# A change to a kernel

A Trainium2 kernel in Tile for eight cores. Each change is traced through the code before it is run; then its result is given, and at the end why.

## The inputs

From the reference program:

~~~python
kernel_name = 'mk_metaformer_d1_conv_nhwc256_r2_9c6d52'
~~~

The reference program's inputs, by name, type and shape, before any split over the cores:

~~~text
x: bfloat16 [1, 256, 64, 128]
L0_conv_protein_pair: bfloat16 [1, 256, 256, 64]
L0_conv_compound_pair: bfloat16 [1, 64, 64, 64]
L0_conv_z_mask: bfloat16 [1, 256, 64, 1]
L0_conv_ln_w: bfloat16 [128]
L0_conv_ln_b: bfloat16 [128]
L0_conv_lnc_w: bfloat16 [64]
L0_conv_lnc_b: bfloat16 [64]
L0_conv_gate_w: bfloat16 [128, 64]
L0_conv_gate_b: bfloat16 [64]
L0_conv_lin_w: bfloat16 [128, 64]
L0_conv_lin_b: bfloat16 [64]
L0_conv_eg_w: bfloat16 [128, 128]
L0_conv_eg_b: bfloat16 [128]
L0_conv_as_w: bfloat16 [64, 128]
L0_conv_as_b: bfloat16 [128]
L0_ffn_Wr: bfloat16 [128, 8]
L0_ffn_br: bfloat16 [8]
L0_ffn_ln_g: bfloat16 [8, 128]
L0_ffn_ln_b: bfloat16 [8, 128]
L0_ffn_W1: bfloat16 [8, 128, 512]
L0_ffn_b1: bfloat16 [8, 512]
L0_ffn_W2: bfloat16 [8, 512, 128]
L0_ffn_b2: bfloat16 [8, 128]
~~~

## The kernel

This version passes the check below.

~~~python
import concourse.bass as bass
import concourse.tile as tile
from concourse import mybir
from concourse.masks import make_identity
BF = mybir.dt.bfloat16
F32 = mybir.dt.float32
AF = mybir.ActivationFunctionType
OP = mybir.AluOpType
AX = mybir.AxisListType
CORES = ("core_a", "core_b", "hbm")
GROUPS = [list(range(8))]
I32 = mybir.dt.int32
C0 = 0.25
CAP = 64
def input_shard_spec():
    return {
        "x": (None, None, CORES, None),
        "L0_conv_z_mask": (None, None, CORES, None),
        "L0_conv_protein_pair": (None, None, None, CORES),
        "L0_conv_compound_pair": (None, None, None, CORES),
    }
def bc(ap, shape):
    return ap.to_broadcast(shape)
def kernel(tc, ins, outs):
    nc = tc.nc
    V, S, G, T, Y = nc.vector, nc.scalar, nc.gpsimd, nc.tensor, nc.sync
    out = outs[0]
    p = "L0_conv_"
    f = "L0_ffn_"
    ins = {k: v[tuple(slice(None) for _ in v.shape)] for k, v in ins.items()}
    x = ins["x"][0].rearrange("(h p) j d -> h p j d", p=128)
    with (
        tc.sbuf_pool(name="cst", bufs=1) as cst,
        tc.sbuf_pool(name="wk", bufs=2) as wk,
        tc.sbuf_pool(name="hb", bufs=3) as hb,
        tc.psum_pool(name="ps", bufs=2) as ps,
        tc.tile_pool(name="dr", bufs=1, space=bass.MemoryType.DRAM) as dr,
    ):
        xs = cst.tile([128, 2, 8, 128], BF, name="xs")
        pp = wk.tile([128, 2, 256, 8], BF, tag="pb", name="pp")
        w1r = wk.tile([128, 8, 512], BF, tag="pb", name="w1r")
        w2 = cst.tile([128, 8, 4, 128], BF, name="w2")
        vz = cst.tile([2, 128], BF, name="vz")
        wcat = cst.tile([128, 256], BF, name="wcat")
        bcat = cst.tile([1, 256], BF, name="bcat")
        msk = cst.tile([128, 2, 8], BF, name="msk")
        wr = cst.tile([128, 8], BF, name="wr")
        br = cst.tile([1, 8], BF, name="br")
        cp = cst.tile([64, 64, 8], BF, name="cp")
        vrow = cst.tile([18, 128], BF, name="vrow")
        asw = cst.tile([64, 128], BF, name="asw")
        asb = cst.tile([1, 128], BF, name="asb")
        b1 = cst.tile([1, 8, 512], BF, name="b1")
        b2d = cst.tile([128, 4, 128], BF, name="b2d")
        ident = cst.tile([128, 128], BF, name="ident")
        make_identity(nc, ident[:])
        G.dma_start(out=bcat[:, 0:64], in_=ins[p + "gate_b"].unsqueeze(0))
        G.dma_start(out=bcat[:, 64:192], in_=ins[p + "eg_b"].unsqueeze(0))
        G.dma_start(out=bcat[:, 192:256], in_=ins[p + "lin_b"].unsqueeze(0))
        G.dma_start(out=msk[:], in_=ins[p + "z_mask"][0].rearrange("(h p) j o -> p h (j o)", p=128))
        for h in range(2):
            Y.dma_start(out=xs[:, h], in_=x[h])
        S.dma_start(out=vz[0:1, :], in_=ins[p + "ln_w"].unsqueeze(0))
        S.dma_start(out=vz[1:2, :], in_=ins[p + "ln_b"].unsqueeze(0))
        S.dma_start(out=wcat[:, 0:64], in_=ins[p + "gate_w"])
        S.dma_start(out=wcat[:, 64:192], in_=ins[p + "eg_w"])
        S.dma_start(out=wcat[:, 192:256], in_=ins[p + "lin_w"])
        S.dma_start(out=wr[:], in_=ins[f + "Wr"])
        for h in range(2):
            Y.dma_start(out=pp[:, h], in_=ins[p + "protein_pair"][0, 128 * h:128 * h + 128])
        Y.dma_start(out=cp[:], in_=ins[p + "compound_pair"][0])
        Y.dma_start(out=w1r[:], in_=ins[f + "W1"].rearrange("e d h -> d e h"))
        Y.dma_start(out=w2[:].rearrange("k e c d -> k e (c d)"), in_=ins[f + "W2"].rearrange("e (k c) d -> k e (c d)", c=4))
        Y.dma_start(out=vrow[0:8, :], in_=ins[f + "ln_g"])
        Y.dma_start(out=vrow[8:16, :], in_=ins[f + "ln_b"])
        for k in range(2):
            Y.dma_start(out=vrow[16:17, 64 * k:64 * k + 64], in_=ins[p + "lnc_w"].unsqueeze(0))
            Y.dma_start(out=vrow[17:18, 64 * k:64 * k + 64], in_=ins[p + "lnc_b"].unsqueeze(0))
        Y.dma_start(out=asw[:], in_=ins[p + "as_w"])
        Y.dma_start(out=asb[:], in_=ins[p + "as_b"].unsqueeze(0))
        Y.dma_start(out=br[:], in_=ins[f + "br"].unsqueeze(0))
        Y.dma_start(out=b1[:].rearrange("p e h -> p (e h)"), in_=ins[f + "b1"].rearrange("e h -> (e h)").unsqueeze(0))
        S.preload_act_table(AF.Gelu)
        orow = cst.tile([1, 2, 128], BF, name="orow")
        V.memset(orow[:, 0], 1.0 / (128 * C0))
        V.memset(orow[:, 1], 1.0)
        c0 = cst.tile([128, 1], F32, name="c0")
        V.memset(c0[:], C0)
        ones = cst.tile([128, 128], BF, name="ones")
        G.memset(ones[:], 1.0)
        mh = cst.tile([128, 16], F32, name="mh")
        G.tensor_scalar(out=mh[:], in0=msk[:].rearrange("p h j -> p (h j)"), scalar1=0.5, scalar2=0.0, op0=OP.mult, op1=OP.add)
        mhx = cst.tile([128, 16, 64], BF, name="mhx")
        G.tensor_copy(out=mhx[:], in_=bc(mh[:].unsqueeze(2), [128, 16, 64]))
        G.memset(b2d[:], 0.0)
        for t in range(4):
            o = 64 * (t % 2) + 8 * t
            Y.dma_start(out=b2d[o:o + 8, t, :], in_=ins[f + "b2"])
        tag = cst.tile([128, 8, 8], I32, name="tag")
        G.iota(tag[:], pattern=[[0, 8], [-1, 8]], base=7, channel_multiplier=0)
        it = cst.tile([128, 64], F32, name="it")
        G.iota(it[:], pattern=[[1, 64]], base=-256, channel_multiplier=0, allow_small_or_imprecise_dtypes=True)
        islot = cst.tile([128, 64, 8], BF, name="islot")
        G.tensor_copy(out=islot[:], in_=bc(it[:].unsqueeze(2), [128, 64, 8]))
        pslot = cst.tile([128, 1], F32, name="pslot")
        for k in range(2):
            G.iota(pslot[64 * k:64 * k + 64, :], pattern=[[0, 1]], base=-256, channel_multiplier=1, allow_small_or_imprecise_dtypes=True)
        tri = cst.tile([128, 128], BF, name="tri")
        G.memset(tri[:], 1.0)
        G.affine_select(out=tri[:], in_=tri[:], pattern=[[1, 128]], compare_op=OP.is_gt, fill=0.0, base=0, channel_multiplier=-1)
        cpT = cst.tile([128, 4, 2, 64], BF, name="cpT")
        G.memset(cpT[:], 0.0)
        asd = cst.tile([128, 2, 128], BF, name="asd")
        G.memset(asd[:], 0.0)
        def tp_tile():
            return ps.tile([128, 1024], BF, tag="tp", name="tp")
        def tpf_tile():
            return ps.tile([128, 512], F32, tag="tp", name="tpf")
        def mm_tile():
            return ps.tile([128, 1024], F32, tag="mm", name="mm")
        def y_tile(dt=F32):
            return ps.tile([128, 512 if dt == F32 else 1024], dt, tag="y", name="y")
        def ln_chain(s, n, nt, specs, rs, nm):
            w = nt * len(specs)
            me, mo, qe, qo = s[:, :, 1], s[:, :, 4], s[:, :, 2], s[:, :, 5]
            d = wk.tile([128, nt], F32, tag=f"d{nt}", name="d")
            q = wk.tile([128, nt], F32, tag=f"q{nt}", name="q")
            v = wk.tile([128, w], F32, tag=f"v{w}", name="v")
            a = wk.tile([128, w], F32, tag=f"a{w}", name="a")
            L = []
            TT = lambda o, i0, i1, op: L.append(lambda: V.tensor_tensor(out=o, in0=i0, in1=i1, op=op))
            TS = lambda o, i0, s1, s2, op0, op1=OP.bypass: L.append(lambda: V.tensor_scalar(out=o, in0=i0, scalar1=s1, scalar2=s2, op0=op0, **({} if s2 is None else {"op1": op1})))
            ST = lambda o, i0, sc, i1, op0, op1: L.append(lambda: V.scalar_tensor_tensor(out=o, in0=i0, scalar=sc, in1=i1, op0=op0, op1=op1))
            TT(d[:], me, mo, OP.subtract)
            TT(q[:], qe, qo, OP.add)
            for k, (mul, eps) in enumerate(specs):
                sl = slice(nt * k, nt * k + nt)
                ST(v[:, sl], d[:], 0.25 * mul, d[:], OP.mult, OP.mult)
                TS(a[:, sl], q[:], mul / n, eps, OP.mult, OP.add)
            if nm is not None:
                TT(nm, me, mo, OP.add)
            TT(v[:], v[:], a[:], OP.add)
            if nm is not None:
                TS(nm, nm, -0.5, None, OP.mult)
            TS(rs.bitcast(I32), v[:].bitcast(I32), -0.5, float(0x5F3759DF), OP.mult, OP.add)
            TT(v[:], v[:], rs, OP.mult)
            ST(a[:], v[:], 0.5, rs, OP.mult, OP.mult)
            ST(rs, a[:], -1.5, rs, OP.add, OP.mult)
            ST(v[:], a[:], -1.5, v[:], OP.add, OP.mult)
            ST(a[:], v[:], 0.5, rs, OP.mult, OP.mult)
            ST(rs, a[:], -1.5, rs, OP.add, OP.mult)
            return L
        def run(*lists):
            lists = [list(l) for l in lists]
            while any(lists):
                for l in lists:
                    if l:
                        l.pop(0)()
        def fold_mat(eng, g, s, nm):
            mt = cst.tile([128, 128], BF, name=nm)
            eng.tensor_scalar(out=mt[:], in0=ident[:], scalar1=g, scalar2=s, op0=OP.mult, op1=OP.add)
            return mt
        st = cst.tile([128, 16, 6], F32, name="st")
        send1 = [cst.tile([128, 8, 8, 8], BF, name=f"send1_{h}") for h in range(2)]
        recv1 = [cst.tile([128, 8, 8, 8], BF, name=f"recv1_{h}") for h in range(2)]
        send2 = [cst.tile([128, 8, 8, 8], BF, name=f"send2_{h}") for h in range(2)]
        recv2 = [cst.tile([128, 8, 8, 8], BF, name=f"recv2_{h}") for h in range(2)]
        gm = cst.tile([128, 2, 8, 128], BF, name="gm")
        ppT = cst.tile([128, 8, 2, 256], BF, name="ppT")
        w1 = cst.tile([128, 8, 512], BF, name="w1")
        wz = cst.tile([128, 256], BF, name="wz")
        csb = cst.tile([128, 16], F32, name="csb")
        lgx = cst.tile([128, 2, 8, 8], F32, name="lgx")
        asb4 = cst.tile([1, 512], BF, name="asb4")
        asbc = cst.tile([128, 128], BF, name="asbc")
        flat = lambda t: t[:].rearrange("p r a b -> p r (a b)")
        with (
            tc.collective(replica_groups=GROUPS, shared_outs=[t[:] for t in recv1 + recv2], sems=4) as cc,
            tc.manual_schedule(engines={mybir.EngineType.PE}),
        ):
            def send(k, dst, src):
                return cc.remote_dma_broadcast_einops(flat(dst), flat(src), remote_sem=cc.sems[k], rearrange="R p S f -> S p R f")
            vt = tp_tile()
            T.transpose(vt[:, 0:2], vz[:], ident[0:2, 0:2])
            vec = cst.tile([128, 2], F32, name="vecz")
            S.copy(out=vec[:], in_=vt[:, 0:2])
            sg = cst.tile([128, 2], F32, name="sgz")
            S.activation(out=sg[:, 0:1], in_=vec[:, 0:1], func=AF.Identity, scale=-1.0 / 128)
            S.activation(out=sg[:, 1:2], in_=vec[:, 1:2], func=AF.Identity, scale=1.0 / (128 * C0), bias=sg[:, 0:1])
            mz = cst.tile([128, 128], BF, name="mz")
            S.activation(out=mz[:], in_=ident[:], func=AF.Identity, scale=vec[:, 0:1], bias=sg[:, 1:2])
            rr, nms = [], []
            for h in range(2):
                for j in range(8):
                    V.bn_stats(out=st[:, h * 8 + j], in_=xs[:, h, j])
                nm = wk.tile([128, 8], F32, tag="nm8", name="nm")
                r = wk.tile([128, 8], F32, tag="r8", name="r")
                run(ln_chain(st[:, h * 8:h * 8 + 8], 128, 8, [(1.0 + 1e-5, 1e-11)], r[:], nm[:]))
                rr.append(r)
                nms.append(nm)
            xrs = []
            for h in range(2):
                xt = y_tile(BF)
                for j in range(8):
                    T.transpose(xt[:, 128 * j:128 * j + 128], xs[:, h, j], ident[:])
                xr = wk.tile([128, 1024], BF, tag="xr", name="xr")
                S.copy(out=xr[:], in_=xt[:])
                xrs.append(xr)
            m = mm_tile()
            T.matmul(m[:, 0:256], mz[:], wcat[:], start=True, stop=False)
            T.matmul(m[:, 0:256], orow[:, 0], bcat[:], start=False, stop=True)
            S.copy(out=wz[:], in_=m[:, 0:256])
            def pair_T(c):
                pt = y_tile(BF)
                ptv = pt[:].rearrange("p (c k i) -> p c k i", c=2, k=2)
                for k in range(2):
                    for kh in range(2):
                        for ih in range(2):
                            T.transpose(ptv[:, k, kh, 128 * ih:128 * ih + 128], pp[:, ih, 128 * kh:128 * kh + 128, c + k], ident[:])
                S.copy(out=ppT[:, c], in_=ptv[:, 0])
                V.tensor_copy(out=ppT[:, c + 1], in_=ptv[:, 1])
            pair_T(0)
            xTs = []
            def normalise(h):
                xh = wk.tile([128, 8, 128], BF, tag="xh", name="xh")
                for j in range(8):
                    (G if j in (2, 4, 7) else V).tensor_scalar(out=xh[:, j], in0=xs[:, h, j], scalar1=nms[h][:, j:j + 1], scalar2=rr[h][:, j:j + 1], op0=OP.add, op1=OP.mult)
                xt = tp_tile()
                xT = wk.tile([128, 1024], BF, tag="xT", name="xT")
                for j in range(8):
                    T.transpose(xt[:, 128 * j:128 * j + 128], xh[:, j], ident[:])
                S.activation(out=xT[:, 0:512], in_=xt[:, 0:512], func=AF.Identity, bias=c0[:], scale=1.0)
                V.tensor_scalar(out=xT[:, 512:1024], in0=xt[:, 512:1024], scalar1=C0, scalar2=None, op0=OP.add)
                xTs.append(xT)
            def gates_mm(h):
                ab = wk.tile([128, 8, 64], BF, tag="ab", name="ab")
                te = wk.tile([128, 8, 192], BF, tag="te", name="te")
                for q in range(2):
                    m = mm_tile()
                    mv = m[:].rearrange("p (t c) -> p t c", t=4)
                    for k in range(4):
                        j = 4 * q + k
                        T.matmul(mv[:, k], xTs[h][:, 128 * j:128 * j + 128], wz[:], start=True, stop=True)
                    js = slice(4 * q, 4 * q + 4)
                    S.activation(out=te[:, js], in_=mv[:, :, 0:192], func=AF.Tanh, scale=0.5)
                    V.scalar_tensor_tensor(out=ab[:, js], in0=te[:, js, 0:64], scalar=1.0, in1=mhx[:, 8 * h + 4 * q:8 * h + 4 * q + 4], op0=OP.add, op1=OP.mult)
                    V.tensor_tensor(out=send1[h][:, :, js, :].rearrange("p s j c -> p j s c"), in0=ab[:, js].rearrange("p j (s c) -> p j s c", s=8),
                                    in1=mv[:, :, 192:256].rearrange("p j (s c) -> p j s c", s=8), op=OP.mult)
                inc1.append(send(h, recv1[h], send1[h]))
                for j in range(8):
                    G.tensor_scalar(out=gm[:, h, j], in0=te[:, j, 64:192], scalar1=1.0, scalar2=mh[:, h * 8 + j:h * 8 + j + 1], op0=OP.add, op1=OP.mult)
            inc1 = []
            normalise(0)
            gates_mm(0)
            normalise(1)
            gates_mm(1)
            for h in range(2):
                cc.wait_inc(cc.sems[h], inc1[h], acquire=[recv1[h][:]])
            ct = y_tile(BF)
            for c in range(8):
                q, k = divmod(c, 2)
                T.transpose(ct[64 * k:64 * k + 64, 64 * q:64 * q + 64], cp[:, :, c], ident[0:64, 0:64])
            for k in range(2):
                V.tensor_copy(out=cpT[64 * k:64 * k + 64, :, k, :], in_=ct[64 * k:64 * k + 64, 0:256].rearrange("p (q j) -> p q j", q=4))
            for c in range(2, 8, 2):
                pair_T(c)
            vt = y_tile(BF)
            T.transpose(vt[:, 0:18], vrow[:], ident[0:18, 0:18])
            vec = cst.tile([128, 18], F32, name="vece")
            V.tensor_copy(out=vec[:], in_=vt[:, 0:18])
            sge = cst.tile([128, 8], F32, name="sge")
            se = cst.tile([128, 8], F32, name="se")
            V.tensor_scalar(out=sge[:], in0=vec[:, 0:8], scalar1=-1.0 / 128, scalar2=None, op0=OP.mult)
            V.scalar_tensor_tensor(out=se[:], in0=vec[:, 8:16], scalar=1.0 / (128 * C0), in1=sge[:], op0=OP.mult, op1=OP.add)
            mc = cst.tile([64, 128], BF, name="mc")
            lb = cst.tile([64, 128], BF, name="lb")
            for k in range(2):
                V.tensor_scalar(out=mc[:, 64 * k:64 * k + 64], in0=ident[0:64, 0:64], scalar1=-1.0 / 64, scalar2=vec[0:64, 16:17], op0=OP.add, op1=OP.mult)
            V.tensor_scalar(out=lb[:], in0=ones[0:64, :], scalar1=vec[0:64, 17:18], scalar2=None, op0=OP.mult)
            mes = [fold_mat(G, vec[:, e:e + 1], se[:, e:e + 1], f"me{e}") for e in range(8)]
            m = y_tile()
            for h in range(2):
                for j in range(8):
                    T.matmul(m[:, 64 * h + 8 * j:64 * h + 8 * j + 8], xrs[h][:, 128 * j:128 * j + 128], wr[:], start=True, stop=True)
            T.matmul(m[:, 128:136], ones[:], wr[:], start=True, stop=True)
            T.matmul(m[:, 136:144], orow[:, 1], br[:], start=True, stop=True)
            V.tensor_copy(out=lgx[:].rearrange("p h j e -> p (h j e)"), in_=m[:, 0:128])
            V.tensor_copy(out=csb[:], in_=m[:, 128:144])
            inc2 = []
            for ih in range(2):
                if ih == 1:
                    m = y_tile()
                    T.matmul(m[:, 0:128], mc[:], asw[:], start=True, stop=True)
                    T.matmul(m[:, 128:256], lb[:], asw[:], start=True, stop=False)
                    T.matmul(m[:, 128:256], orow[:, 1], asb[:], start=False, stop=True)
                    for k in range(2):
                        sl = slice(64 * k, 64 * k + 64)
                        S.copy(out=asd[sl, k], in_=m[sl, 0:128])
                    S.copy(out=asbc[:], in_=m[:, 128:256])
                    V.tensor_copy(out=asb4[:].rearrange("p (k d) -> p k d", k=4), in_=bc(m[0:1, 128:256].unsqueeze(1), [1, 4, 128]))
                at = tp_tile()
                for c in range(8):
                    q, k = divmod(c, 2)
                    T.transpose(at[64 * k:64 * k + 64, 128 * q:128 * q + 128],
                                recv1[ih][:, :, :, c].rearrange("p r j -> p (r j)"), ident[:])
                abT = wk.tile([128, 4, 128], BF, tag="abT", name="abT")
                S.copy(out=abT[:], in_=at[:, 0:512].rearrange("p (q i) -> p q i", q=4))
                bl = mm_tile()
                bv = bl[:, 0:512].rearrange("p (c j) -> p c j", c=8)
                for c in range(8):
                    for kh in range(2):
                        T.matmul(bv[:, c], ppT[:, c, kh, 128 * ih:128 * ih + 128],
                                 recv1[kh][:, :, :, c].rearrange("p r j -> p (r j)"), start=(c == 0 and kh == 0), stop=False, skip_group_check=True)
                for q in range(4):
                    last = T.matmul(bv[:, 2 * q:2 * q + 2], abT[:, q], cpT[:, q], start=False, stop=(q == 3), skip_group_check=True)
                src = bl[:, 0:512].rearrange("p (c r j) -> p r j c", c=8, r=8)
                V.tensor_copy(out=send2[ih][:, 0:4], in_=src[:, 0:4])
                S.copy(out=send2[ih][:, 4:8], in_=src[:, 4:8])
                inc2.append(send(2 + ih, recv2[ih], send2[ih]))
            for ih in range(2):
                cc.wait_inc(cc.sems[2 + ih], inc2[ih], acquire=[recv2[ih][:]])
        tt = cst.tile([128, 16, 128], F32, name="tt")
        xf = cst.tile([128, 16, 128], BF, name="xf")
        sel = cst.tile([128, 16, 8], BF, name="sel")
        pw = cst.tile([128, 4, 64], BF, name="pw")
        cmax = cst.tile([128, 4], BF, name="cmax")
        fin = cst.tile([128, 16, 128], BF, name="fin")
        st2 = cst.tile([128, 16, 6], F32, name="st2")
        st3 = cst.tile([128, 16, 6], F32, name="st3")
        rows = [dr.tile([64, 128], BF, name=f"rows{g}") for g in range(4)]
        xcs, pwts, mys = {}, {}, {}
        class unit:
            def __init__(self, t0, nt):
                self.t0, self.nt = t0, nt
                self.h, self.j0 = divmod(t0, 8)
                self.s2, self.s3 = st2[:, t0:t0 + nt], st3[:, t0:t0 + nt]
                w = lambda sh, tag, dt=F32: wk.tile([128] + sh, dt, tag=f"{tag}{nt}", name=tag)
                self.r, self.nm, self.r2, self.nr = w([nt], "r"), w([nt], "nm"), w([2 * nt], "r2"), w([nt], "nr")
                self.bl = w([nt, 64], "bl", BF)
                big = lambda t4, t8: wk.tile([128, nt, 128], BF, tag=t4 if nt == 4 else t8, name=t4)
                self.cu, self.cv, self.cT = big("cu4", "xh"), big("cv4", "xr"), big("cT4", "xT")
                self.lg, self.l2, self.mx, self.ms = w([nt, 8], "lg"), w([nt, 8], "l2"), w([nt, 8], "mx"), w([nt], "ms")
                self.ti = w([nt, 8], "ti", I32)
                self.m = {}
            def bn(self):
                return [lambda k=k: V.bn_stats(out=self.s2[:, k], in_=recv2[self.h][:, :, self.j0 + k, :]) for k in range(self.nt)]
            def c1(self):
                return ln_chain(self.s2, 64, self.nt, [(1.0, 1e-5)], self.r[:], None)
            def blc(self, k0, eng):
                (S.copy if eng is S else eng.tensor_copy)(out=self.bl[:, k0:k0 + 4].rearrange("p j (d c) -> p j d c", d=8),
                                                          in_=recv2[self.h][:, :, self.j0 + k0:self.j0 + k0 + 4, :].rearrange("p d j c -> p j d c"))
            def scaled(self):
                G.tensor_tensor(out=self.bl[:].rearrange("p j (d c) -> p j d c", d=8), in0=recv2[self.h][:, :, self.j0:self.j0 + 4, :].rearrange("p d j c -> p j d c"),
                                in1=bc(self.r[:].unsqueeze(2).unsqueeze(3), [128, 4, 8, 8]), op=OP.mult)
            def umb(self, ptile):
                m = self.m[0] = ptile()
                for k in range(2):
                    T.matmul(m[:, 256 * k:256 * k + 256], self.bT[:, 128 * k:128 * k + 128], asd[:].rearrange("p a b -> p (a b)"), start=(k == 0), stop=False, skip_group_check=True)
                T.matmul(m[:, 0:512], orow[:, 1], asb4[:], start=False, stop=True, skip_group_check=True)
            def tr(self, k0):
                bt = tp_tile()
                for k in range(2):
                    T.transpose(bt[:, 128 * k:128 * k + 128], self.bl[:, k0 + 2 * k:k0 + 2 * k + 2].rearrange("p a b -> p (a b)"), ident[:])
                self.bT = wk.tile([128, 256], BF, tag="bT", name="bT")
                S.copy(out=self.bT[:], in_=bt[:, 0:256])
            def um(self, k0, ptile):
                m = self.m[k0] = ptile()
                for k in range(2):
                    T.matmul(m[:, 256 * k:256 * k + 256], self.bT[:, 128 * k:128 * k + 128], asd[:].rearrange("p a b -> p (a b)"), start=True, stop=True)
            def cus(self, k0):
                m = self.m[k0]
                return [lambda k=k: V.scalar_tensor_tensor(out=self.cu[:, k0 + k], in0=m[:, 128 * k:128 * k + 128], scalar=self.r[:, k0 + k:k0 + k + 1], in1=asbc[:], op0=OP.mult, op1=OP.add)
                        for k in range(4)]
            def cvs(self, k0, e0, e1, cu=None):
                j = self.j0 + k0
                cu = self.cu[:, k0:k0 + 4] if cu is None else cu
                V.tensor_tensor(out=self.cv[:, k0:k0 + 4], in0=cu, in1=gm[:, self.h, j:j + 4], op=OP.mult)
                for k, eng in ((2, e1), (0, e0)):
                    eng.tensor_tensor(out=tt[:, self.t0 + k0 + k:self.t0 + k0 + k + 2], in0=self.cv[:, k0 + k:k0 + k + 2], in1=xs[:, self.h, j + k:j + k + 2], op=OP.add)
            def s3s(self, k0):
                return [lambda k=k: V.bn_stats(out=self.s3[:, k0 + k], in_=tt[:, self.t0 + k0 + k]) for k in range(4)]
            def c2(self):
                sh = [128, self.nt, 8]
                L = ln_chain(self.s3, 128, self.nt, [(1.0 + 1e-5, 1e-10), (1.0, 1e-5)], self.r2[:], self.nm[:])
                return L[:-2] + [lambda: V.tensor_tensor(out=self.l2[:], in0=bc(self.nm[:].unsqueeze(2), sh), in1=bc(csb[:, 0:8].unsqueeze(1), sh), op=OP.mult)] + L[-2:-1] + [
                    lambda: V.tensor_tensor(out=self.lg[:], in0=self.l2[:], in1=lgx[:, self.h, self.j0:self.j0 + self.nt], op=OP.add)] + L[-1:]
            def ct(self, k0, eng):
                ctp = tp_tile()
                for k in range(4):
                    T.transpose(ctp[:, 128 * k:128 * k + 128], self.cv[:, k0 + k], ident[:])
                (S.copy if eng is S else eng.tensor_copy)(out=self.cT[:, k0:k0 + 4], in_=ctp[:, 0:512].rearrange("p (k d) -> p k d", k=4))
            def mls(self, ptile):
                self.ml = ptile()
                for k in range(self.nt):
                    T.matmul(self.ml[:, 8 * k:8 * k + 8], self.cT[:, k], wr[:], start=True, stop=True)
            def nrs(self):
                V.tensor_tensor(out=self.nr[:], in0=self.nm[:], in1=self.r2[:, 0:self.nt], op=OP.mult)
            def xfs(self, engs):
                for k, eng in enumerate(engs):
                    o, i_ = xf[:, self.t0 + k], tt[:, self.t0 + k]
                    if eng is S:
                        S.activation(out=o, in_=i_, func=AF.Identity, scale=self.r2[:, k:k + 1], bias=self.nr[:, k:k + 1])
                    else:
                        eng.tensor_scalar(out=o, in0=i_, scalar1=self.nm[:, k:k + 1], scalar2=self.r2[:, k:k + 1], op0=OP.add, op1=OP.mult)
            def lgs(self):
                nt, lg, sh = self.nt, self.lg, [128, self.nt, 8]
                return [lambda: V.tensor_tensor(out=lg[:], in0=self.ml[:, 0:8 * nt].rearrange("p (j e) -> p j e", j=nt), in1=lg[:], op=OP.add),
                        lambda: V.tensor_tensor(out=lg[:], in0=lg[:], in1=bc(self.r2[:, nt:2 * nt].unsqueeze(2), sh), op=OP.mult),
                        lambda: V.tensor_tensor(out=lg[:], in0=lg[:], in1=bc(csb[:, 8:16].unsqueeze(1), sh), op=OP.add)]
            def top(self):
                nt, lg, ti, mx, sh = self.nt, self.lg, self.ti, self.mx, [128, self.nt, 8]
                lgi = lg[:].bitcast(I32)
                self.sl = sel[:, self.t0:self.t0 + nt]
                return [lambda: V.tensor_scalar(out=ti[:], in0=lgi, scalar1=31, scalar2=7, op0=OP.arith_shift_right, op1=OP.bitwise_and),
                        lambda: V.tensor_tensor(out=ti[:], in0=ti[:], in1=tag[:, 0:nt], op=OP.bitwise_xor),
                        lambda: V.scalar_tensor_tensor(out=lgi, in0=lgi, scalar=-8, in1=ti[:], op0=OP.bitwise_and, op1=OP.bitwise_or)] + [
                        lambda k=k: V.max(out=mx[:, k], in_=lg[:, k]) for k in range(nt)] + [
                        lambda: V.tensor_tensor(out=self.sl, in0=lg[:], in1=bc(mx[:, :, 1:2], sh), op=OP.is_ge)]
            def slots(self):
                nt, sl, g0, g1 = self.nt, self.sl, self.t0 // 4, (self.t0 + self.nt) // 4
                mp = tpf_tile()
                T.matmul(mp[:, 0:8 * nt], tri[:], sl.rearrange("p j e -> p (j e)"), start=True, stop=True)
                T.matmul(mp[:, 8 * nt:16 * nt], ones[:], sl.rearrange("p j e -> p (j e)"), start=True, stop=True)
                V.scalar_tensor_tensor(out=pw[:, g0:g1, 32:64], in0=sl.rearrange("p (g j) e -> p g (j e)", j=4), scalar=-256.0, in1=mp[:, 0:8 * nt].rearrange("p (g x) -> p g x", x=32), op0=OP.mult, op1=OP.add)
                return [lambda: V.tensor_reduce(out=cmax[:, g0:g0 + 1], in_=mp[:, 8 * nt:16 * nt], axis=AX.X, op=OP.max)]
            def weights(self):
                nt, sl, g0, g1, sh = self.nt, self.sl, self.t0 // 4, (self.t0 + self.nt) // 4, [128, self.nt, 8]
                return [lambda: V.tensor_tensor(out=self.ms[:], in0=self.mx[:, :, 0], in1=self.mx[:, :, 1], op=OP.add),
                        lambda: V.scalar_tensor_tensor(out=self.lg[:], in0=bc(self.ms[:].unsqueeze(2), sh), scalar=-0.5, in1=self.lg[:], op0=OP.mult, op1=OP.add)], [
                        lambda: S.activation(out=self.l2[:], in_=self.lg[:], func=AF.Tanh),
                        lambda: V.scalar_tensor_tensor(out=pw[:, g0:g1, 0:32], in0=self.l2[:].rearrange("p (g j) e -> p g (j e)", j=4), scalar=1.0, in1=sl.rearrange("p (g j) e -> p g (j e)", j=4), op0=OP.add, op1=OP.mult)]
        def onehots(g):
            xcs[g] = wk.tile([128, 8, 4, 64], BF, tag="xc", name="xc", bufs=3)
            pms = [wk.tile([128, 64, 8], BF, tag="pm", name="pm", bufs=4) for k in range(4)]
            return [lambda k=k: V.tensor_tensor(out=pms[k][:], in0=islot[:], in1=bc(pw[:, g, 32 + 8 * k:40 + 8 * k].unsqueeze(1), [128, 64, 8]), op=OP.is_equal) for k in range(4)], pms
        def gather(g, pms, k, m=None):
            m = tpf_tile()[:] if m is None else m
            T.matmul(m, xf[:, 4 * g + k], pms[k][:].rearrange("p s e -> p (s e)"), start=True, stop=True)
            o, i_ = xcs[g][:, :, k, :].rearrange("p e s -> p s e"), m.rearrange("p (s e) -> p s e", s=64)
            if k % 2 == 0 or g == 3 and k == 1:
                S.activation(out=o, in_=i_, func=AF.Identity, bias=c0[:], scale=1.0)
            else:
                V.tensor_scalar(out=o, in0=i_, scalar1=C0, scalar2=None, op0=OP.add)
        def back(g):
            wt = tp_tile()
            for k in range(2):
                T.transpose(wt[64 * k:64 * k + 64, 0:128], pw[:, g], ident[:])
            wgT = wk.tile([128, 128], BF, tag="wgT", name="wgT", bufs=4)
            V.tensor_copy(out=wgT[:], in_=wt[:, 0:128])
            Y.dma_start(out=rows[g][:], in_=wgT[0:64])
            pb = wk.tile([128, 4, 1024], BF, tag="pb", name="pb")
            rv_ = rows[g][:].rearrange("(w q r e) t -> r w q e t", w=2, q=2, r=2)
            for k in range(2):
                Y.dma_start(out=pb[64 * k:64 * k + 64], in_=bc(rv_[k].rearrange("w q e t -> (w q) (e t)").unsqueeze(0), [64, 4, 1024]))
            pwts[g] = wk.tile([128, 2, 8, 128], BF, tag="pwt", name="pwt", bufs=4), wgT, pb
        def ways(g, engs):
            pwt, _, pb = pwts[g]
            pv = pwt[:].rearrange("p q e t -> p q (e t)")
            for k in range(2):
                V.tensor_scalar(out=pv[:, k], in0=pb[:, 2 + k], scalar1=pslot[:], scalar2=None, op0=OP.is_equal)
                engs[k].tensor_tensor(out=pv[:, k], in0=pv[:, k], in1=pb[:, k], op=OP.mult)
        steps = [(g, e) for g in range(4) for e in range(8)]
        hts, ysb = {}, {}
        def up(g, e):
            m = mm_tile()
            for c in range(4):
                T.matmul(m[:, 256 * c:256 * c + 256], w1[:, e, 128 * c:128 * c + 128], xcs[g][:, e].rearrange("p k s -> p (k s)"), start=True, stop=True)
            ht = hb.tile([128, 4, 256], BF, tag="ht", name="ht")
            hts[g, e] = ht
            S.activation(out=ht[:], in_=m[:].rearrange("p (c t) -> p c t", c=4), func=AF.Gelu)
        def down(g, e, y):
            ht = hts.pop((g, e))
            for q in range(2):
                o = y[:, 256 * (e % 2) + 128 * q:256 * (e % 2) + 128 * q + 128]
                for c in range(4):
                    T.matmul(o, ht[:, c, 128 * q:128 * q + 128], w2[:, e, c], start=(c == 0), stop=(c == 3))
        def combine(g, q0, nq, again):
            combine_mm(g, q0, nq, range(8), again)
            deliver(g, [(q0, nq)], again)
        def combine_mm(g, q0, nq, es, again=False):
            pwt, wgT, _ = pwts[g]
            if es[0] == 0:
                mys[g, q0] = [tpf_tile() for r in range(2)]
            with tc.manual_schedule(engines={mybir.EngineType.PE, mybir.EngineType.SP}):
              for e in es:
                for q in range(nq):
                    for r in range(2):
                        o = mys[g, q0][r][:, 128 * q:128 * q + 128]
                        sl = slice(64 * r, 64 * r + 64)
                        if e == 0 and not again:
                            T.matmul(o, wgT[sl], b2d[sl, 2 * (q0 + q) + r], start=(q == 0), stop=False, skip_group_check=True)
                        T.matmul(o, pwt[sl, q0 + q, e], ysb[g][sl, e, q0 + q], start=(again and e == 0 and q == 0), stop=(e == 7), skip_group_check=True)
        def deliver(g, pieces, again=False):
            fvs, evs = [], []
            for q0, nq in pieces:
                nt, t0 = 2 * nq, 4 * g + 2 * q0
                fv = fin[:, t0:t0 + nt]
                base = fv if again else tt[:, t0:t0 + nt]
                for r in range(2):
                    V.scalar_tensor_tensor(out=fv.rearrange("p (q r) d -> p r q d", r=2)[:, r], in0=mys[g, 0][r][:, 128 * q0:128 * q0 + 128 * nq].rearrange("p (q d) -> p q d", q=nq), scalar=0.5,
                                           in1=base.rearrange("p (q r) d -> p r q d", r=2)[:, r], op0=OP.mult, op1=OP.add)
                fvs.append(fv)
                evs.append(wk.tile([128, 8, 128 * nt], BF, tag=f"every{nt}", name="every"))
            with tc.collective(replica_groups=GROUPS, shared_outs=[e[:] for e in evs], sems=len(pieces)) as cc:
                incs = [cc.remote_dma_broadcast_einops(ev[:], fv.rearrange("p j d -> p (j d)"), remote_sem=sem, repeat="R p f -> S p R f") for ev, fv, sem in zip(evs, fvs, cc.sems)]
                for ev, sem, inc in zip(evs, cc.sems, incs):
                    cc.wait_inc(sem, inc, acquire=[ev[:]])
            for (q0, nq), ev in zip(pieces, evs):
                h, j0 = divmod(4 * g + 2 * q0, 8)
                ov = out[0, 128 * h:128 * h + 128].rearrange("p (r j) d -> p r j d", r=8)
                Y.dma_start(out=ov[:, :, j0:j0 + 2 * nq, :], in_=ev[:].rearrange("p r (j d) -> p r j d", j=2 * nq))
        def fullest():
            call = wk.tile([128, 8, 2], BF, tag="call", name="call", bufs=1)
            cm = wk.tile([128, 2], BF, tag="cm", name="cm", bufs=1)
            V.tensor_reduce(out=cm[:], in_=bc(cmax[:].unsqueeze(1), [128, 2, 4]), axis=AX.X, op=OP.max)
            with tc.collective(replica_groups=GROUPS, shared_outs=[call[:]], sems=1) as cc:
                (recv,) = cc.sems
                inc = cc.remote_dma_broadcast_einops(call[:], cm[:], remote_sem=recv, repeat="R p f -> S p R f")
                cc.wait_inc(recv, inc, acquire=[call[:]])
            return call
        def chip_max(call):
            big = wk.tile([128, 1], I32, tag="big", name="big", bufs=1)
            V.tensor_reduce(out=big[:], in_=call[:].rearrange("p r f -> p (r f)"), axis=AX.X, op=OP.max)
            return big
        def fold_w1(e):
            m = y_tile()
            T.matmul(m[:], mes[e][:], w1r[:, e], start=True, stop=False)
            T.matmul(m[:], orow[:, 0], b1[:, e], start=False, stop=True)
            S.copy(out=w1[:, e].rearrange("p (c k) -> p k c", c=4), in_=m[:].rearrange("p (k c) -> p k c", c=4))
        E = mybir.EngineType
        with tc.manual_schedule(engines={E.PE, E.DVE, E.Activation, E.Pool, E.SP}):
            u0, u1 = unit(0, 4), unit(4, 4)
            with tc.issue_after(last.ins):
                for e in range(2):
                    fold_w1(e)
            u0.blc(0, G)
            u1.blc(0, G)
            run(u0.bn())
            run(u0.c1(), u1.bn())
            u0.tr(0)
            u0.um(0, mm_tile)
            run(u0.cus(0))
            u1.tr(0)
            u1.um(0, mm_tile)
            fold_w1(2)
            fold_w1(3)
            u0.cvs(0, V, G)
            u0.ct(0, S)
            u0.mls(tpf_tile)
            for e in range(4, 8):
                fold_w1(e)
            run(u0.s3s(0))
            run(u0.c2(), u1.c1())
            u0.nrs()
            u0.xfs([S] * 4)
            run(u0.lgs())
            run(u0.top(), u1.cus(0))
            cm = u0.slots()
            oh, pm = onehots(0)
            run(oh)
            gm0 = [mm_tile(), mm_tile()]
            u1.cvs(0, G, G)
            for k in range(4):
                gather(0, pm, k, gm0[k // 2][:, 512 * (k % 2):512 * (k % 2) + 512])
            u1.ct(0, V)
            wa0, wb0 = u0.weights()
            run(cm, wa0)
        def front(t0, ce):
            u = unit(t0, 4)
            run(u.bn())
            run(u.c1())
            u.scaled()
            u.tr(0)
            u.umb(tpf_tile)
            u.cvs(0, G, G, u.m[0][:, 0:512].rearrange("p (k d) -> p k d", k=4))
            u.ct(0, ce)
            chain_rest(u, [G] * 4, None)
            return u
        def chain_rest(u, xe, e2):
            for k0 in range(0, u.nt, 4):
                run(u.s3s(k0))
            run(u.c2())
            u.xfs(xe)
        def route(u):
            u.mls(tpf_tile)
            run(u.lgs())
            run(u.top())
            cm = u.slots()
            wa, wb = u.weights()
            run(wa, cm)
            run(wb)
        def dispatch(g):
            oh, pm = onehots(g)
            for k in range(4):
                oh[k]()
                gather(g, pm, k)
        chain_rest(u1, [G, V, G, V], None)
        route(u1)
        dispatch(1)
        with tc.manual_schedule(engines={E.SP}):
            run(wb0)
            back(0)
            u2 = front(8, V)
            back(1)
            route(u2)
            ways(0, (V, V))
            up(*steps[0])
            for n, (g, e) in enumerate(steps):
                if e == 0:
                    ysb[g] = wk.tile([128, 8, 2, 128], BF, tag="ysb", name="ysb")
                if (g, e) == (0, 1):
                    dispatch(2)
                    back(2)
                    u3 = front(12, S)
                if (g, e) == (1, 1):
                    combine(0, 0, 2, False)
                    route(u3)
                    back(3)
                    dispatch(3)
                    ways(1, (V, V))
                if (g, e) == (2, 0):
                    ways(2, (V, V))
                if (g, e) == (3, 0):
                    last_group = tc.manual_schedule(engines={E.SP, E.DVE})
                    last_group.__enter__()
                if (g, e) == (3, 2):
                    ways(3, (V, V))
                if (g, e) == (1, 4):
                    call = fullest()
                if (g, e) == (2, 4):
                    big = chip_max(call)
                if e % 2 == 0:
                    y = y_tile()
                if n + 1 < len(steps):
                    up(*steps[n + 1])
                down(g, e, y)
                if e % 2:
                    ev = ysb[g][:, e - 1:e + 1].rearrange("p e q d -> p (e q d)")
                    if n == 31:
                        S.copy(out=ev[:, 0:256], in_=y[:, 0:256])
                        V.tensor_copy(out=ev[:, 256:512], in_=y[:, 256:512])
                    elif g < 2:
                        S.copy(out=ev, in_=y[:])
                    else:
                        V.tensor_copy(out=ev, in_=y[:])
                if (g, e) in ((2, 1), (3, 0)):
                    combine(g - 1, 0, 2, False)
                if g == 3 and e % 2 and e > 1:
                    combine_mm(3, 0, 2, range(0 if e == 3 else e - 1, e + 1))
            deliver(3, [(0, 1), (1, 1)])
            last_group.__exit__(None, None, None)
            rv = nc.values_load(big[0:1, 0:1], min_val=0, max_val=128)
        with tc.If(rv > CAP):
            V.tensor_scalar(out=islot[:], in0=islot[:], scalar1=64.0, scalar2=None, op0=OP.add)
            V.tensor_scalar(out=pslot[:], in0=pslot[:], scalar1=64.0, scalar2=None, op0=OP.add)
            for g in range(4):
                oh, pm = onehots(g)
                run(oh)
                for k in range(4):
                    gather(g, pm, k)
                back(g)
                ways(g, (V, V))
                ysb[g] = wk.tile([128, 8, 2, 128], BF, tag="ysb", name="ysb")
                for e in range(8):
                    if e % 2 == 0:
                        y = y_tile()
                    up(g, e)
                    down(g, e, y)
                    if e % 2:
                        S.copy(out=ysb[g][:, e - 1:e + 1].rearrange("p e q d -> p (e q d)"), in_=y[:])
                combine(g, 0, 2, True)
~~~

## The check

Each version is built for the chip and then run in the instruction-level simulator with its race detector on. The run must end, and the outputs must be finite and agree with the reference within bounds. A version can fail by a data race, a semaphore race, a deadlock, NaN or inf, wrong values, a read of memory that it has not written, or a refusal by the build. The simulator fills memory that was never written with NaN and refuses most reads of bytes that still belong to an earlier tile. Tile gives a tile its slot at its first write; tiles of one tag take their slots in the order in which the code first writes them, while other ready work may be reordered; a deadlock over slots is found when the kernel is built.

## Change 1, to the kernel above

~~~diff
--- before.py
+++ after.py
@@ -63,14 +63,13 @@
         S.dma_start(out=vz[0:1, :], in_=ins[p + "ln_w"].unsqueeze(0))
         S.dma_start(out=vz[1:2, :], in_=ins[p + "ln_b"].unsqueeze(0))
         S.dma_start(out=wcat[:, 0:64], in_=ins[p + "gate_w"])
-        S.dma_start(out=wcat[:, 64:192], in_=ins[p + "eg_w"])
         S.dma_start(out=wcat[:, 192:256], in_=ins[p + "lin_w"])
-        S.dma_start(out=wr[:], in_=ins[f + "Wr"])
+        Y.dma_start(out=wcat[:, 64:192], in_=ins[p + "eg_w"])
         for h in range(2):
             Y.dma_start(out=pp[:, h], in_=ins[p + "protein_pair"][0, 128 * h:128 * h + 128])
         Y.dma_start(out=cp[:], in_=ins[p + "compound_pair"][0])
+        Y.dma_start(out=wr[:], in_=ins[f + "Wr"])
         Y.dma_start(out=w1r[:], in_=ins[f + "W1"].rearrange("e d h -> d e h"))
-        Y.dma_start(out=w2[:].rearrange("k e c d -> k e (c d)"), in_=ins[f + "W2"].rearrange("e (k c) d -> k e (c d)", c=4))
         Y.dma_start(out=vrow[0:8, :], in_=ins[f + "ln_g"])
         Y.dma_start(out=vrow[8:16, :], in_=ins[f + "ln_b"])
         for k in range(2):
@@ -80,18 +79,20 @@
         Y.dma_start(out=asb[:], in_=ins[p + "as_b"].unsqueeze(0))
         Y.dma_start(out=br[:], in_=ins[f + "br"].unsqueeze(0))
         Y.dma_start(out=b1[:].rearrange("p e h -> p (e h)"), in_=ins[f + "b1"].rearrange("e h -> (e h)").unsqueeze(0))
+        Y.dma_start(out=w2[:].rearrange("k e c d -> k e (c d)"), in_=ins[f + "W2"].rearrange("e (k c) d -> k e (c d)", c=4))
         S.preload_act_table(AF.Gelu)
         orow = cst.tile([1, 2, 128], BF, name="orow")
         V.memset(orow[:, 0], 1.0 / (128 * C0))
         V.memset(orow[:, 1], 1.0)
+        ones = cst.tile([128, 128], BF, name="ones")
+        V.memset(ones[:], 1.0)
         c0 = cst.tile([128, 1], F32, name="c0")
         V.memset(c0[:], C0)
-        ones = cst.tile([128, 128], BF, name="ones")
-        G.memset(ones[:], 1.0)
         mh = cst.tile([128, 16], F32, name="mh")
         G.tensor_scalar(out=mh[:], in0=msk[:].rearrange("p h j -> p (h j)"), scalar1=0.5, scalar2=0.0, op0=OP.mult, op1=OP.add)
-        mhx = cst.tile([128, 16, 64], BF, name="mhx")
-        G.tensor_copy(out=mhx[:], in_=bc(mh[:].unsqueeze(2), [128, 16, 64]))
+        sds = [cst.tile([128, 2, 4, 32], BF, name=f"sds{h}") for h in range(2)]
+        for h in range(2):
+            G.memset(sds[h][:], 0.0)
         G.memset(b2d[:], 0.0)
         for t in range(4):
             o = 64 * (t % 2) + 8 * t
@@ -120,7 +121,7 @@
             return ps.tile([128, 1024], F32, tag="mm", name="mm")
         def y_tile(dt=F32):
             return ps.tile([128, 512 if dt == F32 else 1024], dt, tag="y", name="y")
-        def ln_chain(s, n, nt, specs, rs, nm):
+        def ln_chain(s, n, nt, specs, rs, nm, half=None):
             w = nt * len(specs)
             me, mo, qe, qo = s[:, :, 1], s[:, :, 4], s[:, :, 2], s[:, :, 5]
             d = wk.tile([128, nt], F32, tag=f"d{nt}", name="d")
@@ -148,7 +149,12 @@
             ST(rs, a[:], -1.5, rs, OP.add, OP.mult)
             ST(v[:], a[:], -1.5, v[:], OP.add, OP.mult)
             ST(a[:], v[:], 0.5, rs, OP.mult, OP.mult)
-            ST(rs, a[:], -1.5, rs, OP.add, OP.mult)
+            if half is None:
+                ST(rs, a[:], -1.5, rs, OP.add, OP.mult)
+            else:
+                TS(a[:], a[:], -1.5, 0.5, OP.add, OP.mult)
+                TT(half, a[:], v[:], OP.mult)
+                TT(rs, a[:], rs, OP.mult)
             return L
         def run(*lists):
             lists = [list(l) for l in lists]
@@ -169,6 +175,7 @@
         ppT = cst.tile([128, 8, 2, 256], BF, name="ppT")
         w1 = cst.tile([128, 8, 512], BF, name="w1")
         wz = cst.tile([128, 256], BF, name="wz")
+        zb = cst.tile([128, 256], BF, name="zb")
         csb = cst.tile([128, 16], F32, name="csb")
         lgx = cst.tile([128, 2, 8, 8], F32, name="lgx")
         asb4 = cst.tile([1, 512], BF, name="asb4")
@@ -184,20 +191,22 @@
             T.transpose(vt[:, 0:2], vz[:], ident[0:2, 0:2])
             vec = cst.tile([128, 2], F32, name="vecz")
             S.copy(out=vec[:], in_=vt[:, 0:2])
-            sg = cst.tile([128, 2], F32, name="sgz")
-            S.activation(out=sg[:, 0:1], in_=vec[:, 0:1], func=AF.Identity, scale=-1.0 / 128)
-            S.activation(out=sg[:, 1:2], in_=vec[:, 1:2], func=AF.Identity, scale=1.0 / (128 * C0), bias=sg[:, 0:1])
+            sg = cst.tile([128, 1], F32, name="sgz")
+            S.activation(out=sg[:], in_=vec[:, 0:1], func=AF.Identity, scale=-1.0 / 128)
             mz = cst.tile([128, 128], BF, name="mz")
-            S.activation(out=mz[:], in_=ident[:], func=AF.Identity, scale=vec[:, 0:1], bias=sg[:, 1:2])
-            rr, nms = [], []
+            S.activation(out=mz[:], in_=ident[:], func=AF.Identity, scale=vec[:, 0:1], bias=sg[:])
+            lnb = cst.tile([128, 128], BF, name="lnb")
+            S.activation(out=lnb[:], in_=ones[:], func=AF.Identity, scale=vec[:, 1:2])
+            rr, mrs = [], []
             for h in range(2):
                 for j in range(8):
                     V.bn_stats(out=st[:, h * 8 + j], in_=xs[:, h, j])
-                nm = wk.tile([128, 8], F32, tag="nm8", name="nm")
                 r = wk.tile([128, 8], F32, tag="r8", name="r")
-                run(ln_chain(st[:, h * 8:h * 8 + 8], 128, 8, [(1.0 + 1e-5, 1e-11)], r[:], nm[:]))
+                run(ln_chain(st[:, h * 8:h * 8 + 8], 128, 8, [(1.0 + 1e-5, 1e-11)], r[:], None, sds[h][:].rearrange("p b k x -> p (b k) x")[:, :, 0]))
                 rr.append(r)
-                nms.append(nm)
+                mr = wk.tile([128, 8], F32, tag="mr8", name="mr")
+                G.tensor_tensor(out=mr[:], in0=msk[:, h], in1=r[:], op=OP.mult)
+                mrs.append(mr)
             xrs = []
             for h in range(2):
                 xt = y_tile(BF)
@@ -207,9 +216,11 @@
                 S.copy(out=xr[:], in_=xt[:])
                 xrs.append(xr)
             m = mm_tile()
-            T.matmul(m[:, 0:256], mz[:], wcat[:], start=True, stop=False)
-            T.matmul(m[:, 0:256], orow[:, 0], bcat[:], start=False, stop=True)
+            T.matmul(m[:, 0:256], mz[:], wcat[:], start=True, stop=True)
             S.copy(out=wz[:], in_=m[:, 0:256])
+            T.matmul(m[:, 512:768], lnb[:], wcat[:], start=True, stop=False)
+            T.matmul(m[:, 512:768], orow[:, 1], bcat[:], start=False, stop=True)
+            S.activation(out=zb[:], in_=m[:, 512:768], func=AF.Identity, scale=2.0)
             def pair_T(c):
                 pt = y_tile(BF)
                 ptv = pt[:].rearrange("p (c k i) -> p c k i", c=2, k=2)
@@ -219,41 +230,47 @@
                             T.transpose(ptv[:, k, kh, 128 * ih:128 * ih + 128], pp[:, ih, 128 * kh:128 * kh + 128, c + k], ident[:])
                 S.copy(out=ppT[:, c], in_=ptv[:, 0])
                 V.tensor_copy(out=ppT[:, c + 1], in_=ptv[:, 1])
-            pair_T(0)
-            xTs = []
-            def normalise(h):
-                xh = wk.tile([128, 8, 128], BF, tag="xh", name="xh")
-                for j in range(8):
-                    (G if j in (2, 4, 7) else V).tensor_scalar(out=xh[:, j], in0=xs[:, h, j], scalar1=nms[h][:, j:j + 1], scalar2=rr[h][:, j:j + 1], op0=OP.add, op1=OP.mult)
-                xt = tp_tile()
-                xT = wk.tile([128, 1024], BF, tag="xT", name="xT")
-                for j in range(8):
-                    T.transpose(xt[:, 128 * j:128 * j + 128], xh[:, j], ident[:])
-                S.activation(out=xT[:, 0:512], in_=xt[:, 0:512], func=AF.Identity, bias=c0[:], scale=1.0)
-                V.tensor_scalar(out=xT[:, 512:1024], in0=xt[:, 512:1024], scalar1=C0, scalar2=None, op0=OP.add)
-                xTs.append(xT)
-            def gates_mm(h):
-                ab = wk.tile([128, 8, 64], BF, tag="ab", name="ab")
-                te = wk.tile([128, 8, 192], BF, tag="te", name="te")
+            inc1, gmm = [], {}
+            def gates_x(h, q):
+                m = gmm[h, q] = mm_tile()
+                for k in range(4):
+                    j = 4 * q + k
+                    T.matmul(m[:, 256 * k:256 * k + 256], xrs[h][:, 128 * j:128 * j + 128], wz[:], start=(k % 2 == 0), stop=False, skip_group_check=True)
+            def deviations(h):
+                dt = tp_tile()
                 for q in range(2):
-                    m = mm_tile()
-                    mv = m[:].rearrange("p (t c) -> p t c", t=4)
-                    for k in range(4):
-                        j = 4 * q + k
-                        T.matmul(mv[:, k], xTs[h][:, 128 * j:128 * j + 128], wz[:], start=True, stop=True)
-                    js = slice(4 * q, 4 * q + 4)
-                    S.activation(out=te[:, js], in_=mv[:, :, 0:192], func=AF.Tanh, scale=0.5)
-                    V.scalar_tensor_tensor(out=ab[:, js], in0=te[:, js, 0:64], scalar=1.0, in1=mhx[:, 8 * h + 4 * q:8 * h + 4 * q + 4], op0=OP.add, op1=OP.mult)
-                    V.tensor_tensor(out=send1[h][:, :, js, :].rearrange("p s j c -> p j s c"), in0=ab[:, js].rearrange("p j (s c) -> p j s c", s=8),
-                                    in1=mv[:, :, 192:256].rearrange("p j (s c) -> p j s c", s=8), op=OP.mult)
-                inc1.append(send(h, recv1[h], send1[h]))
+                    T.transpose(dt[:, 128 * q:128 * q + 128], sds[h][:, q].rearrange("p k x -> p (k x)"), ident[:])
+                sdT = wk.tile([128, 256], BF, tag="sdT", name="sdT")
+                V.tensor_copy(out=sdT[:], in_=dt[:, 0:256])
+                return sdT
+            def gates(h, q, sdT, te, ab):
+                m = gmm[h, q]
+                mv = m[:].rearrange("p (t c) -> p t c", t=4)
+                for k in range(4):
+                    T.matmul(mv[:, k], sdT[32 * k:32 * k + 1, 128 * q:128 * q + 128], zb[32 * k:32 * k + 1, :], start=False, stop=(k % 2 == 1), skip_group_check=True)
+                for k in range(4):
+                    S.activation(out=te[:, 4 * q + k], in_=mv[:, k, 0:192], func=AF.Tanh, scale=rr[h][:, 4 * q + k:4 * q + k + 1])
+                js = slice(4 * q, 4 * q + 4)
+                V.scalar_tensor_tensor(out=ab[:, js], in0=te[:, js, 0:64], scalar=1.0, in1=bc(mrs[h][:, js].unsqueeze(2), [128, 4, 64]), op0=OP.add, op1=OP.mult)
+                V.tensor_tensor(out=send1[h][:, :, js, :].rearrange("p s j c -> p j s c"), in0=ab[:, js].rearrange("p j (s c) -> p j s c", s=8),
+                                in1=mv[:, :, 192:256].rearrange("p j (s c) -> p j s c", s=8), op=OP.mult)
+            def gate_tiles():
+                return wk.tile([128, 8, 192], BF, tag="te", name="te"), wk.tile([128, 8, 64], BF, tag="ab", name="ab")
+            def out_gates(h, te):
                 for j in range(8):
                     G.tensor_scalar(out=gm[:, h, j], in0=te[:, j, 64:192], scalar1=1.0, scalar2=mh[:, h * 8 + j:h * 8 + j + 1], op0=OP.add, op1=OP.mult)
-            inc1 = []
-            normalise(0)
-            gates_mm(0)
-            normalise(1)
-            gates_mm(1)
+            gates_x(0, 0)
+            gates_x(0, 1)
+            pair_T(0)
+            for h in range(2):
+                te, ab = gate_tiles()
+                sdT = deviations(h)
+                for q in range(2):
+                    if h == 1:
+                        gates_x(1, q)
+                    gates(h, q, sdT, te, ab)
+                inc1.append(send(h, recv1[h], send1[h]))
+                out_gates(h, te)
             for h in range(2):
                 cc.wait_inc(cc.sems[h], inc1[h], acquire=[recv1[h][:]])
             ct = y_tile(BF)
~~~

### Trace

1. The hunks in order.
 - DMA loads: `eg_w` and `Wr` move to the SP queue, and the `w2` load moves later.
 - `ones` is now set by VectorE. `mhx` goes. `sds[h]`, [128,2,4,32] bf16, is new and zeroed by GpSimd.
 - `ln_chain` gains `half`.
 - `zb` [128,256] is new. `sg` shrinks to one column, and `lnb` is new.
 - `nms` goes and `mrs` (tag `mr8`) comes.
 - The weight fold is split: bank 0 of `m` gives `wz`, and columns 512:768 (bank 1) give `zb`.
 - `normalise` and `gates_mm` give way to `gates_x`, `deviations`, `gates` and `out_gates`. Tags `mm`, `tp`, `sdT`, `te`, `ab` are touched.

2. Moved loads. Each destination keeps its name and full coverage: `wcat` columns 0:64, 64:192 and 192:256 are still all written. Readers of `wr` and `w2` name those tiles, so Tile's dependencies follow `wr` to the new queue and `w2` to its later place. No missing bytes.

3. Does `half` have the right sign and factor? After the first refinement, `rs` and `v` are both multiplied by (a-1.5), about -1, so `rs` is about -1/sd and `v` about -sd. Then `a` = 0.5·v·rs, about 0.5. `TS(a[:], a[:], -1.5, 0.5, OP.add, OP.mult)` gives about -0.5. `half` = a·v is +sd/2 and `rs` = a·rs is +rstd/2. `rs` is still read before its overwrite. Other callers pass no `half` and keep the old line.

4. The algebra.
 - `mz` now holds diag(w) - w/128, so `wz` = w·wcat minus its column mean, and x·wz equals the centred product.
 - `lnb` repeats ln_b along its free dimension, so `lnb.T @ wcat` puts ln_b·wcat on every row. `orow[:, 1]` adds `bcat`, and `scale=2.0` doubles the sum.
 - Adding (sd/2)·zb makes the accumulator sd·pre.
 - Tanh with scale rstd/2 gives tanh(pre/2).
 - `mr` = mask·rstd/2 times (te+1) times sd·pre_lin gives the former product.
 
 The bf16 rounding of sd touches only the bias part. The values agree.

5. Are the new operands written before being read? `sds` is zeroed whole, and `half` then fills x=0 of each of eight blocks through a [128,8] view. `deviations` transposes `sds[h][:, q]` as [128,128], so row 32k of `sdT` columns 128q.. holds the half deviation of j=4q+k. `V.tensor_copy(out=sdT[:], in_=dt[:, 0:256])` reads only columns that two transposes wrote. `zb` has all 128 rows written, so `zb[32 * k:32 * k + 1, :]` is filled for k=0..3. `ones` is written before `lnb` reads it. GpSimd's new operation reads `msk` and `r`, both in SBUF. All covered.

6. PSUM slots. Tag `mm` has two slots of two banks. `m` (the fold) takes slot 0 and `gates_x(0,0)` slot 1. `gates_x(0,1)` takes slot 0 once the copies to `wz` and `zb` finish; neither needs a later PE instruction. `gates_x(1,0)` waits on the tanh and VectorE reads of `gmm[0,0]`, whose `gates` call precedes it on PE. `gates_x(1,1)` waits likewise on `gmm[0,1]`. Tags `tp` and `y` have consumers that depend only on earlier work. No cycle appears. The send and wait pairs keep their semaphores.

7. Accumulation bits. In `gates_x`, k=0 starts bank 0 at columns 0:256. k=1 has `start=False` at 256:512, where the clear has just left the bits unset, so it overwrites. k=2 and k=3 repeat this in bank 1. `gates` has `start=False` throughout and adds. The Trainium skill's PSUM page allows one `first_mm` for groups on disjoint columns of a bank. Closed for the bits.

8. Which PE row tiles do the bias matmuls use? The line is `T.matmul(mv[:, k], sdT[32 * k:32 * k + 1, 128 * q:128 * q + 128], zb[32 * k:32 * k + 1, :], start=False, ...)`. The contraction is K=1, starting at partition 32k:
 - k=0: row tile 0, columns 0:256, bytes 0 to 1023, bank 0 of `m`.
 - k=1: row tile 32, columns 256:512, bytes 1024 to 2047, again bank 0.
 - k=2: row tile 64, bank 1.
 - k=3: row tile 96, bank 1.
 
 All outputs cover 128 partitions, so all four quadrants are shared. Starts of 32, 64 and 96 are legal row positions.

9. Does anything order k=0 against k=1? They are consecutive on PE with no other instruction needing the array between them, and their row groups differ. The Trainium skill's TensorE page says matmuls in distinct row groups run concurrently, starting about 4 ns apart; 256 columns take over 100 ns. Its PSUM page says different row tiles may not access one bank at the same time and that software must keep them apart: from 4 fp32 columns up this was measured as a collision error. Here there are 256 columns. FIFO start and end order does not help, since the streams overlap.

10. Could Tile add the wait? Tile gives two TensorE instructions queue order only, and that does not suffice across row tiles that write one bank; the Tile page's advice is to give each row tile its own PSUM tile. Disjoint columns do not help, because the conflict is per bank. The kernel elsewhere respects this: `mys[g, q0] = [tpf_tile() for r in range(2)]` gives the row tiles at 0 and 64 separate banks. The old gate code used K=128 matmuls, and its K=1 bias term sat at row 0 alone, so the hazard is new. The same pair recurs for k=2,3 and for every h and q.

11. Remaining places. Tanh reads of `mv[:, k, 0:192]` come after the PE writes through tile dependencies on that bank. `mr8` and `r8` have two slots for two live tiles. `gm` still reads `te` and `mh`. SBUF loses `mhx`, `xh`, `xT` and `nm8` and gains smaller tiles, so space is no concern.

12. Weighing. Values, slots and coverage hold. The fault met first is in the first `gates(0, 0, ...)` call: row tiles 0 and 32 write bank 0 of `m` with nothing ordering them. It is present on every schedule because PE order is fixed. The remaining doubt is whether the race detector models concurrent row tiles. The forecast is a PSUM bank conflict, reported as a data race.

Verdict before the run: it fails with a data race (chance of passing: 27 in 100).

### Result

The version failed with a data race.

~~~text
concourse.bass_interp.WorkerRaceCondition: Worker process crashed during simulation: 1 (exit code 1), 2 (exit code 1), 3 (exit code 1), 4 (exit code 1), 5 (exit code 1), 6 (exit code 1), 7 (exit code 1), 8 (exit code 1)
Worker 1 raised bass_rust.PsumBankConflict: PSUM bank conflict (core 0): PE WRITE(mm_310) and the earlier PE WRITE(mm_310) both use PSUM bank 6, partitions 0-31, and nothing orders them: the earlier instruction is PE instruction #78 and engine PE is only synchronized with PE instructions through #76. PSUM collision: two Tensor Engine matmuls from different row tiles (stationary operands at SBUF partitions 0 and 32, tiling mode 32x128) write the same PSUM bank quadrant (partitions 0-127 and 0-127) without ordering. The PE array runs different row tiles of one tiling mode concurrently; on trn2 t [cut]
Prior Instruction I-338 :  PE Matmult out=[dt.float32@mm_310_set:[[1024, 128], [1, 256]]] in=[dt.bfloat16@zb_204_set:[[256, 1], [1, 256]], dt.bfloat16@sdT_336_set:[[256, 1], [1, 128]]] start_tensor_calc=False stop_tensor_calc=False tile_size=(32, 128) tile_position=(0, 0) ldweights=False  layer=timed_kernel
Current Instruction I-339 :  PE Matmult out=[dt.float32@mm_310_set+256:[[1024, 128], [1, 256]]] in=[dt.bfloat16@zb_204_set+8192:[[256, 1], [1, 256]], dt.bfloat16@sdT_336_set+8192:[[256, 1], [1, 128]]] start_tensor_calc=False stop_tensor_calc=True tile_size=(32, 128) tile_position=(32, 0) ldweights=False  layer=timed_kernel
Prior Instruction Traceback:
File "kernel.py", line 271, in kernel
gates(h, q, sdT, te, ab)
File "kernel.py", line 250, in gates
T.matmul(mv[:, k], sdT[32 * k:32 * k + 1, 128 * q:128 * q + 128], zb[32 * k:32 * k + 1, :], start=False, stop=(k % 2 == 1), skip_group_check=True)
~~~

## Trying a fix

Steps 8 to 10 found this fault. In the message (cut after "on trn2 t"), I-338 (k=0, partition 0) and I-339 (k=1, partition 32) write PSUM bank 6 unordered. Giving both columns of a bank one row tile cures k=2,3 as well.

~~~diff
--- before.py
+++ after.py
@@ -154,5 +154,5 @@
             else:
                 TS(a[:], a[:], -1.5, 0.5, OP.add, OP.mult)
-                TT(half, a[:], v[:], OP.mult)
+                TT(half, a[:].rearrange("p (k b) -> p b k", b=2), v[:].rearrange("p (k b) -> p b k", b=2), OP.mult)
                 TT(rs, a[:], rs, OP.mult)
             return L
@@ -203,5 +203,5 @@
                     V.bn_stats(out=st[:, h * 8 + j], in_=xs[:, h, j])
                 r = wk.tile([128, 8], F32, tag="r8", name="r")
-                run(ln_chain(st[:, h * 8:h * 8 + 8], 128, 8, [(1.0 + 1e-5, 1e-11)], r[:], None, sds[h][:].rearrange("p b k x -> p (b k) x")[:, :, 0]))
+                run(ln_chain(st[:, h * 8:h * 8 + 8], 128, 8, [(1.0 + 1e-5, 1e-11)], r[:], None, sds[h][:, :, :, 0]))
                 rr.append(r)
                 mr = wk.tile([128, 8], F32, tag="mr8", name="mr")
@@ -248,5 +248,6 @@
                 mv = m[:].rearrange("p (t c) -> p t c", t=4)
                 for k in range(4):
-                    T.matmul(mv[:, k], sdT[32 * k:32 * k + 1, 128 * q:128 * q + 128], zb[32 * k:32 * k + 1, :], start=False, stop=(k % 2 == 1), skip_group_check=True)
+                    o, b = 32 * (2 * q + k // 2), k % 2
+                    T.matmul(mv[:, k], sdT[o:o + 1, 128 * b:128 * b + 128], zb[o:o + 1, :], start=False, stop=(k % 2 == 1), skip_group_check=True)
                 for k in range(4):
                     S.activation(out=te[:, 4 * q + k], in_=mv[:, k, 0:192], func=AF.Tanh, scale=rr[h][:, 4 * q + k:4 * q + k + 1])
~~~

The half deviation of j now sits at block (j % 2, j // 2), so sdT holds it on row 32*(j // 2), columns 128*(j % 2). With j=4q+k, k=0,1 share one row tile and bank, k=2,3 the next of each; queue order then suffices. Remaining risks are the permuted three-dimensional views, a conflict between the K=128 writes and a row tile at 32 to 96, and a later fault that the crash hid. These are moderate. Chance of passing: 77 in 100.

The patched version passed the check.

The run confirms that the message's conflict is gone and that the values still agree; the patched version was not run on a chip. No conflict was reported for K=128 writes followed by a row tile at 32, 64 or 96. This cures the fault without a wait. It gives up overlap between k=0 and k=1, and between k=2 and k=3; the bank pairs may still overlap. The check reported no other fault in the patched version.

## Why change 1 failed

The rule that decides is on the Trainium skill's PSUM page: different row tiles may not write one bank in the same quadrants at the same time, whatever the columns. Before the change, each j had one K=128 matmul for its 256 gate columns, and the fold's K=1 bias started at partition 0, so these matmuls gave no bank unordered writers from two row tiles. A chip would be harmed: the page gives error 1004 for such writes at 4 or more columns per matmul.

The trace in hindsight. The forecast of the trace was right, and steps 8 to 10 decided it. The result settles the doubt in step 12: the detector does model concurrent row tiles. The pass of the patched version bears out steps 3 to 5 and 7 on values, coverage and accumulation bits as far as the check reaches, since its remapping keeps the same algebra and the same start flags.

To carry over. When a change adds matmuls with K of 64 or less at different start partitions, map each to its row tile and each output to its PSUM bank and quadrants: writers of one bank in one tiling mode that share a quadrant need one row tile, a real wait or an explicit drain, even on disjoint columns.
